# A change to a kernel

A Trainium2 kernel in raw Bass. Each change is traced through the code before it is run; then its result is given, and at the end why.

## The inputs

From the reference program:

~~~python
kernel_name = 'mk_seq_preln_d2_jaxref_r8_327f8a'
~~~

The reference program's inputs, by name, type and shape:

~~~text
L0_attn_h: float32 [4, 1024, 128]
L0_attn_W0: float32 [128, 384]
L0_attn_W1: float32 [128, 384]
L0_ffn_router_w: float32 [128, 8]
L0_ffn_router_b: float32 [8]
L0_ffn_W1: float32 [8, 128, 512]
L0_ffn_b1: float32 [8, 512]
L0_ffn_W2: float32 [8, 512, 128]
L0_ffn_b2: float32 [8, 128]
L1_attn_rms1_w: float32 [128]
L1_attn_rms2_w: float32 [128]
L1_attn_in_proj_w: float32 [512, 128]
L1_attn_conv_w: float32 [256, 4]
L1_attn_conv_b: float32 [256]
L1_attn_x_proj_w: float32 [40, 256]
L1_attn_dt_proj_w: float32 [256, 8]
L1_attn_dt_proj_b: float32 [256]
L1_attn_A_log: float32 [256, 16]
L1_attn_D_skip: float32 [256]
L1_attn_out_proj_w: float32 [128, 256]
L1_attn_fc1_w: float32 [256, 128]
L1_attn_fc1_b: float32 [256]
L1_attn_fc2_w: float32 [256, 256]
L1_attn_fc2_b: float32 [256]
L1_attn_fc3_w: float32 [128, 256]
L1_attn_fc3_b: float32 [128]
L1_ffn_wqkv: float32 [2, 128, 1536]
L1_ffn_q_scale: float32 [2, 64]
L1_ffn_k_scale: float32 [2, 64]
L1_ffn_wo: float32 [2, 512, 128]
L1_ffn_ln_g: float32 [2, 128]
L1_ffn_ln_b: float32 [2, 128]
L1_ffn_w1: float32 [2, 128, 682]
L1_ffn_b1: float32 [2, 682]
L1_ffn_w2: float32 [2, 341, 128]
L1_ffn_b2: float32 [2, 128]
~~~

## The kernel

This version passes the check below. Parts that the changes do not touch are left out, as marked.

~~~python
from collections import namedtuple
from contextlib import ExitStack
import numpy as np
import concourse.bass as bass
from concourse import mybir
F32 = mybir.dt.float32
BF16 = mybir.dt.bfloat16
U32 = mybir.dt.uint32
ACT = mybir.ActivationFunctionType
ALU = mybir.AluOpType
AX_X = mybir.AxisListType.X
P = 128
SEQS = 4
T = 1024
CH = 512
CHUNKS = T // CH
ALL = SEQS * T
EPS_LN = 1e-5
EPS_RMS = 1e-6
PRIME = 2
def done(t):
    return t + 1 + PRIME
# ... lines 23 to 36 left out
def semaphores(ctx, nc, stage, names):
    made = [nc.alloc_semaphore(f"{stage}_{n}") for n in names.split()]
# ... lines 39 to 51 left out
def layer_norm(nc, mem, name, source, into, shifted=False, rms_into=None, loads=(), arriving=None):
    centre, mean = mem["centre"], mem["mean"]
    AHEAD = 4
# ... lines 55 to 58 left out
    with ExitStack() as ctx:
        def sb(what, shape):
            return ctx.enter_context(nc.sbuf_tensor(f"{name}_{what}", shape, F32))
        kinds = 1 if rms_into is None else 2
        square = sb("square", [P, AHEAD, CH])
        log = sb("log", [P, AHEAD, kinds, CH])
        rstd = sb("rstd", [P, AHEAD, kinds, CH])
        hs = sb("shifted", [P, SEQS, 1 + T]) if shifted else None
        bank = [ctx.enter_context(nc.psum_tensor(f"{name}_bank{n}", [P, CH], F32)) for n in range(8)]
        loaded, moved, centred, squared, variance, logged, rooted, through = semaphores(
# ... lines 69 to 156 left out
def return_and_norm(ctx, nc, mem, name, bank, source, into, rms_into):
    centre, mean, ident = mem["centre"], mem["mean"], mem["ident"]
    returned = mem["returned"]
    RING = 4
    CHUNKS_IN = ALL // CH
    square = mem["u"][:, 0, 0:ALL // 2].rearrange("p (n c) -> p n c", n=RING)
    log = mem["u"][:, 1].rearrange("p (n k c) -> p n k c", n=RING, k=2)
    rstd = mem["z"][:, 0].rearrange("p (n k c) -> p n k c", n=RING, k=2)
    back, added, centred, squared, variance, logged, rooted, through = semaphores(
# ... lines 166 to 227 left out
def min_gru(ctx, nc, mem, dram):
    x = mem["x"]
    LAYERS = ((0, 0), (1, 2))
    def sb(name, shape, dt=F32):
        return ctx.enter_context(nc.sbuf_tensor(f"gru_{name}", shape, dt))
# ... lines 233 to 237 left out
    cand, update, keep, gate, value, scan, mix = (
        of.rearrange("p (l k c) -> p l k c", l=2, k=2) for of in (
            mem["u"][:, 0, 0:ALL // 2], mem["u"][:, 0, ALL // 2:], mem["u"][:, 1, 0:ALL // 2], mem["u"][:, 1, ALL // 2:],
            mem["z"][:, 1, 0:ALL // 2], mem["z"][:, 1, ALL // 2:], mem["dt"][:, 1, ALL // 2:]))
# ... lines 242 to 355 left out
E = 8
PARTS = 4
TOKEN_TILES = ALL // P
PER = CH // P
GROUP = 4
PAIR = 2
# ... lines 362 to 364 left out
SMALL = 10
# ... lines 366 to 368 left out
REGION = ALL + P
SPARE_BLOCKS = BLOCKS - TOKEN_TILES
def gru_and_experts(nc, mem, dram):
    with ExitStack() as ctx:
        def sb(name, shape):
            return ctx.enter_context(nc.sbuf_tensor(f"moe_{name}", shape, F32))
# ... lines 375 to 378 left out
             "edge": sb("edge", [P, E, TOKEN_TILES])}
        loads = [(w["router"][:], dram["router_w"]), (w["router_b"][:], dram["router_b"].partition_broadcast(P)),
# ... lines 381 to 392 left out
def experts(ctx, nc, mem, dram, w, loads, gru):
    x, mean, ident, centre = mem["x"], mem["mean"], mem["ident"], mem["centre"]
    LAST_CHUNK = 2 * SEQS - 1
    def sb(name, shape, dt=F32):
        return ctx.enter_context(nc.sbuf_tensor(f"moe_{name}", shape, dt))
    w1, w2, b1, b2, router, router_b, order, before, ones, index, numbers, edge = (w[name] for name in (
        "w1", "w2", "b1", "b2", "router", "router_b", "order", "before", "ones", "index", "numbers", "edge"))
    square, centred = (mem["dt"][:, 0, n * PAIR * CH:(n + 1) * PAIR * CH].rearrange("p (k c) -> p k c", k=PAIR)
                       for n in range(2))
    power = sb("power", [P, PAIR * PER])
# ... lines 403 to 452 left out
    small, later = semaphores(ctx, nc, "moe", "small later")
# ... lines 454 to 615 left out
    def _(act):
        for name in "columns act".split():
            act.sem_inc(s[name], PRIME)
        def squared(p, k):
            t = FRONTS[p][k]
            act.wait_ge(s["centred"], t + 1)
# ... lines 622 to 625 left out
            nc.scalar.activation(centred[:, t % 2], of[:], ACT.Copy).then_inc(s["squared"], 1)
        def varied(p):
# ... lines 628 to 632 left out
            nc.scalar.activation(power[:, 0:tiles(p)], of_variance(p), ACT.Ln, bias=EPS_LN).then_inc(s["varied"], 1)
# ... lines 634 to 681 left out
        for b in range(0, PAIRS):
# ... lines 683 to 685 left out
            for m in range(2 * GROUP):
                i = b * 2 * GROUP + m
                act.wait_ge(s["up"], done(i))
                act.wait_ge(s["down"], freed(i))
                for c in range(PARTS):
                    last = nc.scalar.activation(hidden[:, m % 2, c], bank[2 + m % 2][:, c * P:(c + 1) * P],
# ... lines 692 to 697 stand in the diff
        def scatter(p, k, first, last):
            t = FRONTS[p][k]
            pool.wait_ge(s["cleared_tile"], 1)
            pool.wait_ge(s["rows"], t + 1)
# ... lines 702 to 734 left out
    def _(dve):
# ... lines 736 to 741 left out
        def ready():
            dve.wait_ge(small, 16 * SMALL)
# ... lines 744 to 748 left out
        def choose(p):
# ... lines 750 to 755 left out
            nc.vector.tensor_tensor(logits, of_logits(p), rstd[:, p % 2, 0:n].unsqueeze(2).broadcast_to([P, n, E]),
                                    ALU.mult).then_inc(s["scaled"], 1)
            dve.wait_ge(s["scaled"], p + 1)
            nc.vector.tensor_tensor(logits, logits, router_b[:].unsqueeze(1).broadcast_to([P, n, E]),
                                    ALU.add).then_inc(s["biased"], 1)
# ... lines 761 to 766 left out
            nc.vector.tensor_tensor(logits, logits, order[:].unsqueeze(1).broadcast_to([P, n, E]),
                                    ALU.mult).then_inc(s["preferred"], 1)
# ... lines 769 to 810 left out
        nc.vector.tensor_tensor(further[:], filled_regions.unsqueeze(2)
                                .broadcast_to([1, E, TOKEN_TILES]), edge[0:1], ALU.is_gt).then_inc(s["fills"], 1)
        dve.wait_ge(s["fills"], 1)
        nc.vector.tensor_reduce(blocks[:], further[:], AX_X, ALU.add).then_inc(s["blocks"], 1)
# ... lines 815 to 824 left out
        nc.vector.tensor_reduce(expert_no[:], passed[:], AX_X, ALU.add).then_inc(s["expert_no"], 1)
        dve.wait_ge(s["expert_no"], 2)
        dve.wait_ge(s["shift"], 1)
        nc.vector.tensor_tensor(passed[:], passed[:], blocks[:].unsqueeze(1).broadcast_to([1, BLOCKS, E]),
                                ALU.mult).then_inc(s["shifted"], 1)
        nc.vector.tensor_scalar(expert_no[:], expert_no[:], float(E - 1), None, ALU.min
                                ).then_inc(s["clipped"], 1)
        dve.wait_ge(s["shifted"], 1)
        nc.vector.tensor_reduce(skipped[:], passed[:], AX_X, ALU.add).then_inc(s["shifted"], 1)
        dve.wait_ge(s["clipped"], 1)
        nc.vector.tensor_copy(block_expert[:], expert_no[:]).then_inc(s["block_expert"], 1)
        dve.wait_ge(s["shifted"], 2)
        nc.vector.tensor_tensor(block_start[:], skipped[:], slots_before[0:1], ALU.add).then_inc(s["start"], 1)
        dve.wait_ge(s["block_expert"], 1)
        dve.wait_ge(later, 16 * (len(loads) - SMALL))
# ... lines 840 to 858 left out
        def result(b, g):
            dve.wait_ge(s["emptied"], freed(b * 2 + g))
            dve.wait_ge(s["down"], done(b * 2 * GROUP + g * GROUP + GROUP - 1))
            nc.vector.tensor_tensor(out_rows[:, g], bank[4 + g][:].rearrange("p (j d) -> p j d", j=GROUP),
                                    b2_now[:, g * GROUP:(g + 1) * GROUP], ALU.add).then_inc(s["out"], 1)
# ... lines 864 to 875 left out
        dve.wait_ge(s["emptied"], freed(2 * PAIRS - 1))
        for of, first in ((5, 0), (4, GROUP // 2)):
            dve.wait_ge(s["down"], done(BLOCKS - GROUP + first + GROUP // 2 - 1))
            blocks_of = slice(first, first + GROUP // 2)
# ... lines 880 to 887 stand in the diff
        "centred spread_squared variance spread_logged rooted ready operands")
STATES = 16
CHUNK_STEPS = STATES
ALL_STEPS = 2 * SEQS * STATES
# ... lines 892 to 896 left out
AHEAD, BEHIND = 2, 4
def up_to(n, each=1):
    return (n + 1) * each
# ... lines 900 to 905 left out
MAMBA = (("dbc_w", "dbc_w", [P, 2, P], F32), ("out_w", "out_w", [P, 2, P], F32),
         ("rms_w", "rms1", [P, 1], F32), ("conv_w", "conv_w", [P, 2, 4], F32), ("conv_b", "conv_b", [P, 2], F32),
         ("skip", "skip", [P, 2], F32), ("a_log", "a_log", [P, 2, STATES], F32), ("dt_w", "dt_w", [P, 2 * P], F32),
         ("unit", "unit", [P, 1], F32))
def mamba_weights(ctx, nc):
    return {name: ctx.enter_context(nc.sbuf_tensor(f"ssm_{name}", shape, dt)) for name, _, shape, dt in MAMBA}
# ... lines 912 to 914 left out
def home(ctx, nc):
    return {name: ctx.enter_context(nc.sbuf_tensor(f"home_{name}", [P, 2, ALL], F32)) for name in ("dt", "u", "z")}
def mamba_and_attention(nc, mem, dram):
    ident, branch = mem["ident"], mem["branch"]
    x, mean, centre = mem["x"], mem["mean"], mem["centre"]
    RING = 4
    B_RING = 3
    C0, DA0, Y0, W0, W1 = 1, 2, 4, 6, 7
    with ExitStack() as ctx:
        ring = ExitStack()
        def kept(name, shape):
            return ctx.enter_context(nc.sbuf_tensor(f"ssm_{name}", shape, F32))
        def sb(name, shape, dt=F32):
            return ring.enter_context(nc.sbuf_tensor(f"ssm_{name}", shape, dt))
        dt, u, z = mem["dt"], mem["u"], mem["z"]
        x0 = dt[:, 0]
        in_w = dt[:, 1, 0:4 * P]
        dbc_w, out_w, rms_w, conv_w, conv_b, skip, a_log, dt_w, unit = (mem[name] for name, _, _, _ in MAMBA)
# ... lines 933 to 938 left out
        decay = sb("decay", [P, 2, STATES])
# ... lines 940 to 949 left out
        raw = [shared[:, :, k * 2 * CH:k * 2 * CH + 3 + CH] for k in range(CHUNKS)]
# ... lines 951 to 957 left out
        s = dict(zip(SSM.split(), semaphores(ctx, nc, "ssm", SSM)))
        r = dict(zip(SCAN.split(), semaphores(ctx, nc, "scan", SCAN)))
# ... lines 960 to 968 left out
        def real(i):
            return 0 <= i < ALL_STEPS
        def attended(i):
# ... lines 972 to 976 left out
        def _(sp):
            def load_b(i):
                t, n = divmod(i, STATES)
                if real(i - B_RING):
                    sp.wait_ge(r["dbu"], up_to(i - B_RING))
                    sp.wait_ge(b_loaded[i % B_RING], 16 * (i // B_RING))
                if n == 0:
                    sp.wait_ge(b_stored[t % 2], 16 * (2 + t // 2))
                sp.dma_start(b_all[:, i % B_RING], b_rows[n:n + 1, t * CH:(t + 1) * CH].partition_broadcast(P)
                             ).then_inc(b_loaded[i % B_RING], 16)
            for to, name in ((pick, "pick"), (fc1, "fc1"), (fc2, "fc2"), (rms2, "rms2"), (mlp_b, "mlp_b")):
                sp.dma_start(to[:], dram[name]).then_inc(r["weights"], 16)
            for t in range(2 * SEQS):
                sp.wait_ge(s["low"], done(t))
                sp.dma_start(b_rows[:, t * CH:(t + 1) * CH], low[0:2 * STATES, t % 2]).then_inc(b_stored[t % 2], 16)
# ... lines 992 to 1007 stand in the diff
                    a = apart_through(i - 2) - 1
                    if a >= 2:
                        sp.wait_ge(r["seen_apart"], a - 1)
# ... lines 1011 to 1015 left out
                if FROM <= i < FROM + len(loads):
                    to, of = loads[i - FROM]
                    sp.dma_start(to, of).then_inc(r["operands"], 16)
            for to, of in loads[ALL_STEPS + 2 - FROM:]:
# ... lines 1020 to 1023 left out
            for m, n in enumerate(b_loaded):
                sp.wait_ge(n, 16 * len(range(m, ALL_STEPS, B_RING)))
            for n in c_loaded:
                sp.wait_ge(n, 16 * (apart_through(ALL_STEPS - 1) // 2))
# ... lines 1028 to 1044 stand in the diff
                    t = b * 2 + k
                    pe.wait_ge(s["u"], done(t))
                    pe.wait_ge(s["rest1"], freed(t))
                    for half in range(2):
                        last = nc.tensor.matmul(bank[k][:], dbc_w[:, half], u[:, half, cols(t)],
                                                start=half == 0, stop=half == 1)
                    last.then_inc(s["dbc"], 1)
                for k in range(2):
# ... lines 1053 to 1060 left out
                    last.then_inc(s["dtraw"], 1)
# ... lines 1062 to 1064 left out
            for i in range(LAST_STEP + 1):
# ... lines 1066 to 1098 left out
                if t is not None:
# ... lines 1100 to 1102 left out
                    nc.tensor.matmul(bank[W1][:], mean[:], chunk_of(dt[:, 0], t), start=True, stop=True
                                     ).then_inc(r["power"], 1)
                t = posted(i, 5)
                if t is not None:
# ... lines 1107 to 1109 left out
                    pe.wait_ge(r["logged"], up_to(t))
# ... lines 1111 to 1133 left out
                if t is not None:
                    pe.wait_ge(r["x"], up_to(t))
                    nc.tensor.matmul(bank[W1][:], centre[:], chunk_of(x, t), start=True, stop=True
                                     ).then_inc(r["centred"], 1)
                t = posted(i, 15)
                if t is not None:
                    pe.wait_ge(r["spread_squared"], up_to(t))
                    nc.tensor.matmul(bank[W0][:], mean[:], chunk_of(dt[:, 0], t), start=True, stop=True
                                     ).then_inc(r["variance"], 1)
                if i == OPENS + BEHIND:
                    attend.tensor_start()
                if attended(i - BEHIND) is not None:
                    attend.tensor_step(attended(i - BEHIND))
            for g in range(attended_through(LAST_STEP - BEHIND), LAST + 1):
                attend.tensor_step(g)
        @block.scalar
        def _(act):
            for name in "raw tap z u low hi size small dtlog".split():
# ... lines 1152 to 1160 stand in the diff
                    t = b * 2 + k
                    act.wait_ge(s["dbc"], done(t))
                    act.wait_ge(s["dtraw"], freed(t))
                    act.wait_ge(b_stored[k], b * 16 + 16)
                    nc.scalar.activation(low[:, k], bank[k][:], ACT.Identity, bias=unit[:]).then_inc(s["low"], 1)
                    nc.scalar.activation(parts[:, cols(t)], bank[k][:], ACT.Copy).then_inc(s["hi"], 1)
# ... lines 1167 to 1173 stand in the diff
                        nc.scalar.activation(raw[1][:, :, 0:3], raw[0][:, :, CH:CH + 3], ACT.Copy)
                    for half in range(2):
                        last = nc.scalar.activation(raw[k][:, half, 3:3 + CH], bank[4 * k + half][:], ACT.Copy)
                    last.then_inc(s["raw"], 1)
                    act.wait_ge(s["u"], freed(t))
                    for half in range(2):
# ... lines 1180 to 1185 stand in the diff
                else:
                    reduced(0)
                if live(1):
                    act.wait_ge(s["conv"], done(t - 1))
                    act.wait_ge(s["zeroed"], 1)
# ... lines 1191 to 1194 left out
            act.preload_act_table_set("natural_log_exp_and_others")
            for b in range(0, SEQS):
                if b >= 1:
                    reduced(b)
                for k in range(2):
                    t = b * 2 + k
                    act.wait_ge(s["dtraw"], done(t))
# ... lines 1202 to 1204 left out
                    nc.scalar.activation(size[:, k], size[:, k], ACT.Exp, scale=-1.0).then_inc(s["small"], 1)
                    act.wait_ge(s["small"], done(t))
                    nc.scalar.activation(size[:, k], size[:, k], ACT.Ln, bias=1.0).then_inc(s["dtlog"], 1)
            act.wait_ge(s["decay_ready"], 1)
            act.wait_ge(s["dt"], done(2 * SEQS - 1))
            act.wait_ge(s["dtraw"], done(2 * SEQS - 1))
            def log_and_root(t, of, to, logged, rooted):
                at = chunk_of(dt[:, 1], t)
                nc.scalar.activation(at, bank[of][:], ACT.Ln, bias=EPS_RMS if of == W1 else EPS_LN
                                     ).then_inc(logged, 1)
                act.wait_ge(logged, up_to(t))
                nc.scalar.activation(at if to is None else to, at, ACT.Exp, scale=-0.5).then_inc(rooted, 1)
            for i in range(LAST_STEP + 1):
                if real(i - 2):
                    t, n = divmod(i - 2, STATES)
                    for half in range(2):
                        if real(i - 3):
                            act.wait_ge(r[f"state{half}"], up_to(i - 3))
                        nc.scalar.activation(bank[DA0 + half][:], chunk_of(dt[:, half], t), ACT.Exp,
                                             scale=decay[:, half, n:n + 1]).then_inc(r[f"da{half}"], 1)
# ... lines 1225 to 1236 left out
                if t is not None:
                    act.wait_ge(r["power"], up_to(t))
# ... lines 1239 to 1257 left out
                if t is not None:
                    act.wait_ge(r["centred"], up_to(t))
# ... lines 1260 to 1262 left out
                if t is not None:
                    act.wait_ge(r["variance"], up_to(t))
# ... lines 1265 to 1270 left out
        def _(pool):
            def increments(t):
# ... lines 1273 to 1275 left out
                nc.gpsimd.tensor_tensor(dtu[:, t % 2], dt[:, :, t * CH:(t + 1) * CH], u[:, :, t * CH:(t + 1) * CH],
                                        ALU.mult).then_inc(r["dtu"], 1)
            increments(0)
            pool.wait_ge(s["conv"], done(2 * SEQS - 1))
            for i in range(LAST_STEP + 1):
                if real(i):
# ... lines 1282 to 1286 left out
                    pool.wait_ge(b_loaded[i % B_RING], 16 * (i // B_RING + 1))
                    if real(i - RING):
                        pool.wait_ge(r["state1"], up_to(i - RING))
                    nc.gpsimd.tensor_tensor(dbu[:, i % RING], dtu[:, t % 2],
                                            b_all[:, i % B_RING:i % B_RING + 1, :].broadcast_to([P, 2, CH]), ALU.mult
                                            ).then_inc(r["dbu"], 1)
                j = i - 2
                if real(j) and j % STATES in APART:
# ... lines 1295 to 1301 left out
                    nc.gpsimd.tensor_tensor(seen[:, j % 2], state[:, j % RING],
                                            c_all[:, a % 2:a % 2 + 1].broadcast_to([P, 2, CH]), ALU.mult
                                            ).then_inc(r["seen_apart"], 1)
                if attended(i - AHEAD) is not None:
                    attend.gpsimd_step(attended(i - AHEAD))
            for g in range(attended_through(LAST_STEP - AHEAD), LAST + 1):
                attend.gpsimd_step(g)
        @block.vector
        def _(dve):
            for name in "conv0 conv1 conv rest1 mid rest2 parts dt".split():
                dve.sem_inc(s[name], PRIME)
# ... lines 1313 to 1321 stand in the diff
                    dve.wait_ge(s["tap"], done(t))
                    for tap, finished in ((2, "conv0"), (1, "conv1"), (0, "conv")):
                        for half in range(2):
                            at = raw[k][:, half, tap:tap + CH]
                            last = nc.vector.scalar_tensor_tensor(conv[:, k, half], at,
                                                                  conv_w[:, half, tap:tap + 1],
                                                                  conv[:, k, half], ALU.mult, ALU.add)
                        last.then_inc(s[finished], 1)
                        if tap:
                            dve.wait_ge(s[finished], done(t))
            dve.wait_ge(r["weights"], 80)
            nc.vector.tensor_scalar(fc1[:], fc1[:], rms2[:, 0:1], None, ALU.mult).then_inc(r["fc1_folded"], 1)
            for b in range(0, SEQS):
                for k in range(2):
# ... lines 1336 to 1340 left out
                    nc.vector.tensor_scalar(parts[64:128, cols(t)], rest[64:128, k], 1.0, None, ALU.mult).then_inc(s["mid"], 1)
# ... lines 1342 to 1345 left out
                    nc.vector.tensor_scalar(parts[96:128, cols(t)], rest[96:128, k], 1.0, None, ALU.mult).then_inc(s["parts"], 1)
# ... lines 1347 to 1353 left out
            for i in range(LAST_STEP + 1):
# ... lines 1355 to 1389 left out
                if real(j) and j % STATES not in APART:
# ... lines 1391 to 1394 left out
                    nc.vector.tensor_tensor(seen[:, j % 2], state[:, j % RING],
                                            bank[C0][:].unsqueeze(1).broadcast_to([P, 2, CH]),
                                            ALU.mult).then_inc(r["seen"], 1)
# ... lines 1398 to 1403 left out
HEADS = 8
# ... lines 1405 to 1412 left out
LAYERS = 2
PER_LAYER = SEQS * TILES
ALL_TILES = LAYERS * PER_LAYER
PER_CHUNK = CH // TILE
LAYER_CHUNKS = ALL // CH
ALL_CHUNKS = LAYERS * LAYER_CHUNKS
# ... lines 1419 to 1423 left out
def attend_operands(ctx, nc, mem):
    def sb(name, shape, dt=F32):
        return ctx.enter_context(nc.sbuf_tensor(f"ffn_{name}", shape, dt))
# ... lines 1427 to 1452 left out
def attend_loads(mem, dram, layer):
    loads = [(mem["wqkv"][layer], dram["wqkv"][layer]),
# ... lines 1455 to 1461 left out
    for c, (first, size) in enumerate(HID_PARTS):
        loads.append((mem["w2"][0:size, layer, c], dram["w2"][layer, first:first + size]))
    for n, name in enumerate(("q_scale", "k_scale")):
        row = dram[name][layer:layer + 1]
        loads.append((mem["scales"][:, layer, 0, n], row.partition_broadcast(P)))
# ... lines 1467 to 1473 stand in the diff
OPERANDS = 16 * LAYERS * (8 + PARTS_OF_HID + 6)
Attention = namedtuple("Attention", "sync_program tensor_start tensor_step scalar_step gpsimd_step "
                                    "vector_start vector_step")
def attention(ctx, nc, mem, dram, r):
    x, branch, ident, centre, mean = (mem[name] for name in ("x", "branch", "ident", "centre", "mean"))
    def sb(name, shape, dt=F32):
        return ctx.enter_context(nc.sbuf_tensor(f"at_{name}", shape, dt))
    wqkv, wo, turn, scales, w1, w2, ln_g, ln_b, b1, b2 = (mem[name] for name in (
        "wqkv", "wo", "turn", "scales", "w1", "w2", "ln_g", "ln_b", "b1", "b2"))
    qk, square, prob, qT, pT, oT, hidden, normed = (mem[name] for name in (
        "qk", "square", "prob", "qT", "pT", "oT", "hidden", "normed"))
# ... lines 1485 to 1487 left out
    hs2 = sb("hs2", [P, 2, 1 + T])
    direct = sb("direct", [P, TURNED, 2 * INNER])
    crossed = square
    sums = sb("sums", [P, 2, 2 * HEADS])
    floor = sb("floor", [P, 2, 2 * HEADS])
    log = sb("log", [P, 2, 2 * HEADS])
    rnorm = sb("rnorm", [P, 2, 2 * HEADS])
# ... lines 1495 to 1500 left out
    power = sb("power", [P, CH])
    ln = sb("ln", [P, CH])
    rstd = sb("rstd", [P, CH])
    two = ctx.enter_context(nc.psum_tensor("at_two", [P, 2, CH], F32))
    scores = ctx.enter_context(nc.psum_tensor("at_scores", [P, 2, CH], F32))
    one = ctx.enter_context(nc.psum_tensor("at_one", [P, CH], F32))
    glu = [ctx.enter_context(nc.psum_tensor(f"glu_bank{n}", [P, CH], F32)) for n in range(3)]
    GATE_BANK, VALUE_BANK, WO_BANK, VARIANCE_BANK, DOWN_BANK = (1, 2, 0), (2, 0, 2), 1, 2, 0
# ... lines 1509 to 1514 stand in the diff
        return n % TILES == 0
    def chunk_at(g, step):
        c, phase = divmod(g - FIRST - step, PER_CHUNK)
        return c if phase == 0 and 0 <= c < ALL_CHUNKS else None
    def sequence(buffer, c):
        return buffer[:, c // CHUNKS % 2, c % CHUNKS * CH:(c % CHUNKS + 1) * CH]
    def mixes(n):
        return 16 * sum(2 for m in range(n % 2, n + 1, 2) if not opens(m))
    def sync_program():
        def shift(q):
            if q < SEQS:
                sp.wait_ge(r["ready"], up_to(q * CHUNKS + CHUNKS - 1))
            for c in range(q * CHUNKS, (q + 1) * CHUNKS):
                k = c % CHUNKS
# ... lines 1529 to 1534 left out
        sp.wait_ge(s["edge"], 2)
        shift(0)
        for g in range(LAST + 1):
            if real(g) and g % TILES == 3 and g + TILES < ALL_TILES:
                q = g // TILES + 1
                sp.wait_ge(s["hs"], 4 * 16 * q)
                if q >= 2:
                    sp.wait_ge(s["qk_proj"], up_to((q - 1) * TILES - 1))
                if q >= SEQS:
# ... lines 1544 to 1550 stand in the diff
                    sp.wait_ge(s["centred"], up_to((q - 1) * CHUNKS - 1))
                of = chunk_of(branch, c)
                sp.wait_ge(s["hs2"], 32 * c)
                sp.dma_start(hs2[0:64, q % 2, k * CH:(k + 1) * CH], of[0:64]).then_inc(s["hs2"], 16)
                sp.dma_start(hs2[64:128, q % 2, 1 + k * CH:1 + (k + 1) * CH], of[64:128]).then_inc(s["hs2"], 16)
            if real(g) and not opens(g):
                sp.wait_ge(s["v_copied"], up_to(g))
# ... lines 1558 to 1563 left out
            c = chunk_at(g, 7)
# ... lines 1565 to 1570 left out
    def tensor_start():
        pe.wait_ge(r["operands"], OPERANDS)
        for layer in range(LAYERS):
            for m in range(2):
                for p, (first, size) in enumerate(HID_PARTS):
                    at = (layer * 2 + m) * PARTS_OF_HID + p
                    last = nc.tensor.matmul(glu[0][0:size, at:at + 1],
                                            w1[:, layer, m * HID + first:m * HID + first + size],
                                            ln_b[:, layer:layer + 1], start=True, stop=True)
        last.then_inc(s["lb_done"], 1)
    def to_rows(c):
# ... lines 1582 to 1584 left out
        else:
            pe.wait_ge(r["ready"], up_to(2 * SEQS - 1))
        for m in range(4):
            last = nc.tensor.matmul(glu[WO_BANK][:], wo[c // LAYER_CHUNKS][:, m], oT[:, m // 2, m % 2],
# ... lines 1589 to 1603 stand in the diff
        return nc.tensor.matmul(glu[to][0:size, :],
                                w1[:, c // LAYER_CHUNKS, m * HID + first:m * HID + first + size],
                                normed, start=True, stop=True)
    def gates(c):
        pe.wait_ge(s["normed"], up_to(c))
        pe.wait_ge(s["logged"], up_to(c))
        if c == 0:
            pe.wait_ge(s["folded"], 1)
# ... lines 1612 to 1622 left out
    def down(c, parts):
        for p in parts:
            size = HID_PARTS[p][1]
            pe.wait_ge(s["prod"], c * PARTS_OF_HID + max(p, 1) + 1)
            last = nc.tensor.matmul(glu[DOWN_BANK][:], w2[0:size, c // LAYER_CHUNKS, p], hidden[p][0:size],
# ... lines 1628 to 1630 left out
    def tensor_step(g):
        n = g - SCORE
        if real(n):
# ... lines 1634 to 1636 left out
            if real(g - 1):
                pe.wait_ge(s["qk_copied"], up_to(g - 1))
            for half, name in enumerate(("qT", "kT")):
# ... lines 1640 to 1643 left out
                last.then_inc(s[name], 1)
        if chunk_at(g, 4) is not None:
            gates(chunk_at(g, 4))
        if chunk_at(g, 5) is not None:
# ... lines 1648 to 1655 stand in the diff
            at = hs[:, g // TILES % 2, g % TILES * TILE:(g % TILES + 1) * TILE]
            if real(n):
                pe.wait_ge(s["kT_copied"], up_to(n))
            elif real(g - 1):
                pe.wait_ge(s["qk_copied"], up_to(g - 1))
# ... lines 1661 to 1664 left out
            last.then_inc(s["qk_proj"], 1)
            if real(g - OUT):
                pe.wait_ge(s["oT_copied"], up_to(g - OUT))
            elif real(g - 1):
                pe.wait_ge(s["v_copied"], up_to(g - 1))
            nc.tensor.matmul(one[:], at, wqkv[g // PER_LAYER][:, 2 * INNER:], start=True, stop=True
                             ).then_inc(s["v_proj"], 1)
        if chunk_at(g, 0) is not None:
            to_rows(chunk_at(g, 0))
        if chunk_at(g, 1) is not None:
            centring(chunk_at(g, 1))
        if chunk_at(g, 6) is not None:
            down(chunk_at(g, 6), (0, 1))
        if chunk_at(g, 7) is not None:
            down(chunk_at(g, 7), (2,))
        m = g - VALUE
        if real(m):
            pe.wait_ge(s["weighted"], up_to(m))
            if real(g):
                pe.wait_ge(s["qk_copied"], up_to(g))
# ... lines 1685 to 1692 left out
        if real(n):
            pe.wait_ge(s["kT_copied"], up_to(n))
            if real(n - 1):
                pe.wait_ge(s["shifted"], up_to(n - 1))
# ... lines 1697 to 1703 left out
            else:
                pe.wait_ge(s["masked"], n)
# ... lines 1706 to 1730 left out
        if real(n):
            pe.wait_ge(s["pT_copied"], up_to(n))
            if real(g):
                pe.wait_ge(s["v_copied"], up_to(g))
            elif real(n - 1):
# ... lines 1736 to 1750 left out
                            last = nc.tensor.matmul(one[to, at:at + WINDOW],
                                                    values_of[:, n % HELD, h * HEAD:(h + 1) * HEAD],
                                                    pT[:, pair + 4 * odd, q * WINDOW:(q + 1) * WINDOW],
                                                    start=True, stop=True)
# ... lines 1755 to 1761 stand in the diff
        nc.scalar.activation(rstd[:], ln[:], ACT.Exp, scale=-0.5).then_inc(s["rooted"], 1)
    def gelus(c):
        if c >= 1:
            act.wait_ge(s["down"], up_to(c - 1))
        for p, (first, size) in enumerate(HID_PARTS):
            act.wait_ge(s["gates"], c * PARTS_OF_HID + p + 1)
            nc.scalar.activation(hidden[p][0:size], glu[GATE_BANK[p]][0:size, :], ACT.Gelu,
                                 bias=b1[0:size, c // LAYER_CHUNKS, 1, p:p + 1]).then_inc(s["gelu"], 1)
    def squares(g):
        act.wait_ge(s["qk_copied"], up_to(g))
        if real(g - 2):
            act.wait_ge(s["added"], up_to(g - 2))
        nc.scalar.activation(square[g % 2], qk[g % 2], ACT.Square).then_inc(s["square"], 1)
    def scalar_step(g):
# ... lines 1776 to 1800 left out
        if real(n):
            act.wait_ge(s["shifted"], up_to(n))
            nc.scalar.activation(prob[n % 2], prob[n % 2], ACT.Exp).then_inc(s["prob"], 1)
        n = g - SCORE
        if real(n) and n >= 1:
            if n == 1:
                act.wait_ge(s["masks"], 32)
            act.wait_ge(s["shifted"], up_to(n - 1))
            opening = int(opens(n))
            nc.scalar.activation(scores[:].rearrange("p a (h j) -> p (a h) j", h=4),
                                 mask[:, opening:opening + 1].broadcast_to([P, HEADS, TILE]), ACT.Copy
                                 ).then_inc(s["masked"], 1)
        n = g - NORM
        if real(n):
            act.wait_ge(s["floor"], up_to(n))
            nc.scalar.activation(log[:, n % 2], floor[:, n % 2], ACT.Ln, scale=2.0 ** 30
                                 ).then_inc(s["log"], 1)
            act.wait_ge(s["log"], up_to(n))
            if real(n - 2):
                act.wait_ge(s["scaled"], up_to(n - 2))
            nc.scalar.activation(rnorm[:, n % 2], log[:, n % 2], ACT.Exp, scale=-0.5,
                                 bias=float(15 * np.log(2.0))).then_inc(s["rnorm"], 1)
# ... lines 1823 to 1825 left out
        if real(g):
            act.wait_ge(s["qk_proj"], up_to(g))
            if g == 0:
                act.wait_ge(r["ready"], up_to(2 * SEQS - 3))
            if real(g - 2):
                act.wait_ge(s["crossed"], up_to(g - 2))
# ... lines 1832 to 1888 left out
    def tables(layer):
# ... lines 1890 to 1893 left out
    def fold():
        dve.wait_ge(s["lb_done"], 1)
# ... lines 1896 to 1903 left out
        last.then_inc(s["folded"], 1)
    def prods(c, parts):
        for p in parts:
# ... lines 1907 to 1909 left out
            nc.vector.scalar_tensor_tensor(hidden[p][0:size], glu[VALUE_BANK[p]][0:size, :],
                                           b1[0:size, c // LAYER_CHUNKS, 0, p:p + 1], hidden[p][0:size],
                                           ALU.add, ALU.mult).then_inc(s["prod"], 1)
    def leave(c):
# ... lines 1914 to 1917 left out
        else:
            dve.wait_ge(s["hs2"], up_to(c, 32))
        nc.vector.scalar_tensor_tensor(to, glu[DOWN_BANK][:], b2[:, c // LAYER_CHUNKS:c // LAYER_CHUNKS + 1], to,
                                       ALU.add, ALU.add).then_inc(s["branch"], 1)
    def vector_step(g):
        n = g - NORM
        if real(n):
            dve.wait_ge(s["square"], up_to(n))
            nc.vector.tensor_reduce(sums[:, n % 2], square[n % 2].rearrange("p (h d) -> p h d", d=HEAD),
                                    AX_X, ALU.add).then_inc(s["sums"], 1)
            dve.wait_ge(s["sums"], up_to(n))
            if real(n - 2):
                dve.wait_ge(s["log"], up_to(n - 2))
            nc.vector.tensor_scalar(floor[:, n % 2], sums[:, n % 2], 1e-24, None, ALU.max
                                    ).then_inc(s["floor"], 1)
            if real(n - TURNED):
                dve.wait_ge(s["kT"], up_to(n - TURNED))
            if n % PER_LAYER == 0:
                dve.wait_ge(s["tables"], 2 * (n // PER_LAYER + 1))
            table = turn[n // PER_LAYER]
            for m in range(2):
                of = qk[n % 2][:, m * INNER:(m + 1) * INNER].rearrange("p (h d) -> p h d", d=HEAD)
                to = direct[:, n % TURNED, m * INNER:(m + 1) * INNER].rearrange("p (h d) -> p h d", d=HEAD)
                nc.vector.tensor_tensor(
                    to, of, table[:, 0, n % TILES, m:m + 1].broadcast_to([P, HEADS, HEAD]), ALU.mult)
            for half in range(2):
                h0, h1 = 32 * half, 32 * (1 - half)
                for m in range(2):
                    of = qk[n % 2][:, m * INNER:(m + 1) * INNER].rearrange("p (h d) -> p h d", d=HEAD)
                    to = crossed[n % 2][:, m * INNER:(m + 1) * INNER].rearrange("p (h d) -> p h d", d=HEAD)
                    last = nc.vector.tensor_tensor(
                        to[:, :, h0:h0 + 32], of[:, :, h1:h1 + 32],
                        table[:, 1, n % TILES, m:m + 1, h0:h0 + 32].broadcast_to([P, HEADS, 32]), ALU.mult)
            last.then_inc(s["crossed"], 1)
        n = g - EXP
        if real(n):
            dve.wait_ge(s["prob"], up_to(n))
            nc.vector.tensor_reduce(total[:, n % 2], prob[n % 2], AX_X, ALU.add).then_inc(s["total"], 1)
# ... lines 1956 to 1959 left out
        if g == 0:
            tables(1)
            fold()
        c = chunk_at(g, 0)
        if c is not None:
# ... lines 1965 to 1970 stand in the diff
        if chunk_at(g, 6) is not None:
            prods(chunk_at(g, 6), (2,))
        c = chunk_at(g, 3)
        if c is not None:
# ... lines 1975 to 1977 left out
            nc.vector.tensor_tensor(normed, glu[WO_BANK][:], rstd[:], ALU.mult).then_inc(s["normed"], 1)
        if chunk_at(g, 7) is not None:
            leave(chunk_at(g, 7))
        n = g - SCORE
        if real(n):
            dve.wait_ge(s["sim"], up_to(n))
            of = scores[:].rearrange("p a (h j) -> p (a h) j", h=4)
# ... lines 1985 to 1990 left out
            nc.vector.tensor_tensor(prob[n % 2], of,
                                    peak[:, n % 2].unsqueeze(2).broadcast_to([P, HEADS, TILE]),
                                    ALU.subtract).then_inc(s["shifted"], 1)
# ... lines 1994 to 1998 left out
        mem = {name: ctx.enter_context(nc.sbuf_tensor(name, shape, F32)) for name, shape in (
            ("x", [P, ALL]), ("branch", [P, ALL]), ("centre", [P, P]), ("mean", [P, P]), ("ident", [P, P]))}
# ... lines 2001 to 2010 left out
def shape_constants():
    eye = np.eye(P, dtype=np.float32)
    mean = np.full((P, P), 1.0 / P, np.float32)
# ... lines 2014 to 2019 left out
    masked = np.where(own, key > query, query > key)
# ... lines 2021 to 2037 left out
    edge = (np.arange(E)[:, None] * REGION + np.arange(TOKEN_TILES)[None, :] * P).astype(np.float32)
    return {"numbers": numbers, "before": np.triu(np.ones((P, P), np.float32), 1), "index": index, "edge": edge.reshape(1, -1), "ones": np.ones((P, P), np.float32), "order": order, "eye16": eye.astype(bf16), "mask": mask.astype(bf16), "turn": turn, "ident": eye, "unit": (np.arange(P) == 40).astype(np.float32)[:, None], "mean": mean, "centre": eye - mean, "pick": pick.astype(mybir.dt.np(BF16))}
def laid_out(i):
# ... lines 2041 to 2043 left out
    dbc = np.zeros((2 * P, P), x_proj.dtype)
# ... lines 2045 to 2088 left out
def kernel(**inputs):
# ... lines 2090 to 2095 left out
    dram = {k[3:]: nc.dram_tensor(k, v.shape, mybir.dt.from_np(v.dtype), kind="ExternalInput").ap()
# ... lines 2097 to 2101 left out
~~~

## The check

Each version is built for the chip and then run in the instruction-level simulator with its race detector on. The run must end, and the outputs must be finite and agree with the reference within bounds. A version can fail by a data race, a semaphore race, a deadlock, NaN or inf, wrong values, a read of memory that it has not written, or a refusal by the build. The simulator fills memory that was never written with NaN and refuses most reads of bytes that still belong to an earlier tile. The race detector takes semaphore waits and drains, with what follows from them, as order. Queue order serves between TensorE's matmuls and transposes, except in the row-tile case below; on another engine it does not order a compute instruction's write after an earlier compute instruction's read, whatever the distance. It also counts as data races, when nothing orders them, two engines on one PSUM bank and 32-partition quadrant, reads included; two matmuls from different row tiles of one tiling mode into one bank and quadrant; and two Pool instructions in which different Q7 cores both read or both write the same 16 partitions, the cores being counted from each operand's start partition. A wait on an engine's compute instruction covers its earlier compute instructions. Most reads of SBUF or PSUM bytes last written under another tensor's name are refused, padding included.

## Change 1, to the kernel above

~~~diff
--- before.py
+++ after.py
@@ -692,6 +692,9 @@
                                                 ACT.Gelu, bias=b1_now[:, m % 4, c:c + 1])
                 last.then_inc(s["act"], 1)
         returning.scalar_program()
+        act.wait_ge(later, 16 * (len(loads) - SMALL))
+        nc.scalar.activation(mem["a_log"][:], mem["a_log"][:], ACT.Exp)
+        act.preload_act_table_set("silu_and_others")
     @block.gpsimd
     def _(pool):
         pool.sem_inc(s["emptied"], PRIME)
@@ -880,8 +883,10 @@
             nc.vector.tensor_tensor(out_rows[:, 1, blocks_of],
                                     bank[of][:].rearrange("p (j d) -> p j d", j=GROUP)[:, blocks_of],
                                     b2_now[:, GROUP:][:, blocks_of], ALU.add).then_inc(s["out"], 1)
+        in_w = mem["dt"][:, 1, 0:4 * P]
+        nc.vector.tensor_scalar(in_w, in_w, mem["rms_w"][:, 0:1], None, ALU.mult)
         returning.vector_program()
-SSM = ("folded zeroed decay decay_ready uz raw tap z conv0 conv1 "
+SSM = ("zeroed decay_ready u_in uz raw tap z conv0 conv1 "
        "conv u dbc low hi rest1 mid rest2 parts dtraw size small dtlog dt")
 SCAN = ("dtu c da0 da1 dbu state0 state1 carried seen seen_apart y gated out branch "
         "weights fc3 fc1_folded squared power logged rstd normed up hidden0 half hidden1 down x "
@@ -992,16 +997,18 @@
                 if t == 0:
                     for n in range(B_RING):
                         load_b(n)
+                if t == 2:
+                    load_b(B_RING)
             sp.wait_ge(s["dbc"], done(2 * SEQS - 1))
             sp.dma_start(fc3[:], dram["fc3"]).then_inc(r["fc3"], 16)
             loads = attend_loads(mem, dram, 0) + attend_loads(mem, dram, 1)
             FROM = POST + (SEQS - 1) * STATES + 24
             for i in range(ALL_STEPS + 2):
-                if i == B_RING:
+                if i == B_RING + 1:
                     sp.wait_ge(s["dtraw"], done(2 * SEQS - 1))
                     for m in b_stored:
                         sp.wait_ge(m, 16 * (1 + SEQS))
-                if real(i) and i >= B_RING:
+                if real(i) and i > B_RING:
                     load_b(i)
                 if real(i - 2) and (i - 2) % STATES in APART:
                     t, n = divmod(i - 2, STATES)
@@ -1028,17 +1035,17 @@
             attend.sync_program()
         @block.tensor
         def _(pe):
-            for name in "uz dbc dtraw".split():
+            for name in "u_in uz dbc dtraw".split():
                 pe.sem_inc(s[name], PRIME)
-            pe.wait_ge(s["folded"], 1)
             for b in range(0, SEQS):
                 for k in range(2):
                     t = b * 2 + k
                     pe.wait_ge(s["z"], freed(t))
-                    for m in range(4):
+                    for m, made in enumerate((None, "u_in", None, "uz")):
                         last = nc.tensor.matmul(bank[4 * k + m][:], in_w[:, m * P:(m + 1) * P], x0[:, cols(t)],
                                                 start=True, stop=True)
-                    last.then_inc(s["uz"], 1)
+                        if made:
+                            last.then_inc(s[made], 1)
             pe.wait_ge(s["z"], done(2 * SEQS - 2))
             for b in range(0, SEQS):
                 for k in range(2):
@@ -1152,9 +1159,6 @@
                 act.sem_inc(s[name], PRIME)
             for n in b_stored:
                 act.sem_inc(n, 16)
-            act.preload_act_table_set("natural_log_exp_and_others")
-            nc.scalar.activation(decay[:], a_log[:], ACT.Exp).then_inc(s["decay"], 1)
-            act.preload_act_table_set("silu_and_others")
             act.wait_ge(s["zeroed"], 1)
             def reduced(b):
                 for k in range(2):
@@ -1167,7 +1171,7 @@
             def step(b, k, live):
                 t = b * 2 + k
                 if live(0):
-                    act.wait_ge(s["uz"], done(t))
+                    act.wait_ge(s["u_in"], done(t))
                     act.wait_ge(s["conv"], freed(t))
                     act.wait_ge(s["raw"], freed(t + 1))
                     if k == 1:
@@ -1180,6 +1184,7 @@
                         last = nc.scalar.activation(conv[:, k, half], bank[4 * k + half][:], ACT.Identity,
                                                     scale=conv_w[:, half, 3:4], bias=conv_b[:, half:half + 1])
                     last.then_inc(s["tap"], 1)
+                    act.wait_ge(s["uz"], done(t))
                     for half in range(2):
                         last = nc.scalar.activation(z[:, half, cols(t)], bank[4 * k + 2 + half][:], ACT.Silu)
                     last.then_inc(s["z"], 1)
@@ -1313,9 +1318,7 @@
             nc.vector.memset(raw[0][:, :, 0:3], 0.0).then_inc(s["zeroed"], 1)
             for half in range(2):
                 nc.vector.tensor_scalar(skip_w[:, half], ident[:], skip[:, half:half + 1], None, ALU.mult)
-            nc.vector.tensor_scalar(in_w, in_w, rms_w[:, 0:1], None, ALU.mult).then_inc(s["folded"], 1)
-            dve.wait_ge(s["decay"], 1)
-            nc.vector.tensor_scalar(decay[:], decay[:], -1.0, None, ALU.mult).then_inc(s["decay_ready"], 1)
+            nc.vector.tensor_scalar(decay[:], a_log[:], -1.0, None, ALU.mult).then_inc(s["decay_ready"], 1)
             for b in range(0, SEQS):
                 for k in range(2):
                     t = b * 2 + k
@@ -1467,7 +1470,7 @@
         for to, of in ((0, 32), (32, 0)):
             loads.append((mem["scales"][:, layer, 1, n, to:to + 32], row[:, of:of + 32].partition_broadcast(P)))
     return loads
-FFN = ("masked zeroed edge tables lb_done folded v_proj qk_proj v_copied qk_copied square sums floor log rnorm crossed "
+FFN = ("mixed_last masked zeroed edge tables lb_done folded v_proj qk_proj v_copied qk_copied square sums floor log rnorm crossed "
        "added scaled qT kT qT_copied kT_copied sim peak shifted prob total inv weighted pT pT_copied av oT_copied "
        "wo attended centred squared variance logged rooted normed gates gelu values prod down branch summed "
        "masks hs hs2 mixed0 mixed1 stored")
@@ -1509,6 +1512,7 @@
     s = dict(zip(FFN.split(), semaphores(ctx, nc, "ffn", FFN)))
     mixed = (s["mixed0"], s["mixed1"])
     sp, pe, act, pool, dve = nc.sync, nc.tensor, nc.scalar, nc.gpsimd, nc.vector
+    LAST_CHUNK_OF_ALL = ALL_CHUNKS - 1
     def real(n):
         return 0 <= n < ALL_TILES
     def opens(n):
@@ -1544,7 +1548,7 @@
                     sp.wait_ge(s["branch"], up_to((q - SEQS) * CHUNKS + CHUNKS - 1))
                 shift(q)
             c = chunk_at(g, 0)
-            if c is not None:
+            if c is not None and c != LAST_CHUNK_OF_ALL:
                 sp.wait_ge(s["attended"], up_to(c))
                 k, q = c % CHUNKS, c // CHUNKS
                 if q >= 2:
@@ -1589,15 +1593,24 @@
                                     start=m == 0, stop=m == 3)
         last.then_inc(s["wo"], 1)
     def centring(c):
-        pe.wait_ge(s["hs2"], up_to(c, 32))
-        pe.wait_ge(s["attended"], up_to(c))
+        if c == LAST_CHUNK_OF_ALL:
+            pe.wait_ge(s["hs2"], up_to(c - 1, 32))
+            pe.wait_ge(s["mixed_last"], 1)
+            pe.wait_ge(s["attended"], up_to(c))
+        else:
+            pe.wait_ge(s["hs2"], up_to(c, 32))
+            pe.wait_ge(s["attended"], up_to(c))
         nc.tensor.matmul(glu[WO_BANK][:], centre[:], sequence(hs2, c), start=True, stop=True
                          ).then_inc(s["centred"], 1)
+    def variance_bank(c):
+        return scores[:, 1] if c == LAST_CHUNK_OF_ALL else glu[VARIANCE_BANK][:]
     def variance(c):
         pe.wait_ge(s["squared"], up_to(c))
-        if c >= 1:
+        if c == LAST_CHUNK_OF_ALL:
+            pe.wait_ge(s["shifted"], up_to(ALL_TILES - 1))
+        elif c >= 1:
             pe.wait_ge(s["prod"], up_to(c - 1, PARTS_OF_HID))
-        nc.tensor.matmul(glu[VARIANCE_BANK][:], mean[:], power[:], start=True, stop=True
+        nc.tensor.matmul(variance_bank(c), mean[:], power[:], start=True, stop=True
                          ).then_inc(s["variance"], 1)
     def up(c, m, p, to):
         first, size = HID_PARTS[p]
@@ -1648,8 +1661,11 @@
             values(chunk_at(g, 5), (0, 1))
         if chunk_at(g, 6) is not None:
             values(chunk_at(g, 6), (2,))
-        if chunk_at(g, 3) is not None:
-            variance(chunk_at(g, 3))
+        c = chunk_at(g, 3)
+        if c is not None and c != LAST_CHUNK_OF_ALL:
+            variance(c)
+        if chunk_at(g, 2) == LAST_CHUNK_OF_ALL:
+            variance(LAST_CHUNK_OF_ALL)
         if real(g):
             if opens(g):
                 pe.wait_ge(s["hs"], 64 * (g // TILES + 1))
@@ -1755,7 +1771,7 @@
             last.then_inc(s["av"], 1)
     def root(c):
         act.wait_ge(s["variance"], up_to(c))
-        nc.scalar.activation(ln[:], glu[VARIANCE_BANK][:], ACT.Ln, bias=EPS_LN).then_inc(s["logged"], 1)
+        nc.scalar.activation(ln[:], variance_bank(c), ACT.Ln, bias=EPS_LN).then_inc(s["logged"], 1)
         act.wait_ge(s["logged"], up_to(c))
         if c >= 1:
             act.wait_ge(s["normed"], up_to(c - 1))
@@ -1965,6 +1981,12 @@
             at = chunk_of(branch, c)
             dve.wait_ge(s["wo"], up_to(c))
             dve.wait_ge(s["hs"], 64 * (c // CHUNKS + 1))
+            if c == LAST_CHUNK_OF_ALL:
+                k, q = c % CHUNKS, c // CHUNKS
+                dve.wait_ge(s["centred"], up_to((q - 1) * CHUNKS - 1))
+                nc.vector.tensor_tensor(hs2[0:64, q % 2, k * CH:(k + 1) * CH], at[0:64], glu[WO_BANK][0:64, :], ALU.add)
+                nc.vector.tensor_tensor(hs2[64:128, q % 2, 1 + k * CH:1 + (k + 1) * CH], at[64:128],
+                                        glu[WO_BANK][64:128, :], ALU.add).then_inc(s["mixed_last"], 1)
             nc.vector.tensor_tensor(at, at, glu[WO_BANK][:], ALU.add).then_inc(s["attended"], 1)
         if chunk_at(g, 5) is not None:
             prods(chunk_at(g, 5), (0, 1))
~~~

### Trace

1. Hunks in order.
   - Experts, ACT: after `returning.scalar_program()`, a wait on `later`, an in-place Exp on `a_log`, and a silu table preload.
   - Experts, DVE: folds `rms_w` into `in_w` = `dt[:,1,0:512]`.
   - `SSM`: drops `folded` and `decay`, adds `u_in`.
   - SP: `load_b(3)` moves to t == 2, and the long waits move from i == 3 to i == 4.
   - PE: `u_in` after m=1, `uz` after m=3, and the `folded` wait goes.
   - ACT: the decay Exp goes; `u_in` is waited on before tap, `uz` before z.
   - DVE: the fold goes; `decay` comes from `a_log` directly.
   - `FFN`: adds `mixed_last`.
   - Last chunk (15): SP skips its `hs2` DMAs, DVE writes `hs2` itself, `centring` waits differ, variance goes to `scores[:, 1]` one step earlier, and `root` reads that bank.

2. `a_log` and `in_w`. ACT waits `16 * (len(loads) - SMALL)` on `later` before Exp, and DVE has the same wait earlier. The old code read both in the ssm stage with no wait of its own, so the loads belong to the earlier stage. The load list itself is left out. The value is right: `decay` = exp(a_log) * -1.0, shapes [P, 2, 16] on both sides. Neither new write increments anything itself; the block boundary, whose code is not printed, stands between them and their readers in the next block. `a_log` itself already crossed that boundary after its DMA. No fault is shown.

3. `u_in`. PE primes it with 2, and each t adds 1 at m=1. At t=0 ACT waits done(0)=3, at t=7 it waits 10, and 2+8=10. Matmuls complete in program order, so m=0 is covered too. While ACT reads banks 4k and 4k+1, PE writes 4k+2 and 4k+3, which are other banks. z then waits `uz` done(t) before reading those. PE reuses the bank set only after z freed(t).

4. Does `conv` done still protect `in_w` and `x0`? It no longer implies that m=2,3 of t=7 have finished. The DVE write of dt chunk 0 covers `in_w`. It consumes the `size`/`dtlog` results, and ACT makes those in the loop after z(7), which waited for `uz` done(7). The exact dt lines are left out, but the printed `dtlog` chain passes through that wait.

5. `load_b(3)` at t=2 waits `dbu` >= 1 and `b_loaded[0]` >= 16. Can that hang? dbu(0) needs dt(0), all conv, and b_loaded[0]=16, which was issued at t=0. ACT gives dtlog(0) in b=0. Before that it needs only `reduced(0)`, whose `b_stored` bound 16 is primed. `reduced(1)` needs 32 on each, from stores 0 and 1, both issued. `reduced(2)` with k=1 needs 48, from store 3, which SP holds back until dbu(0), but dbu(0) does not need `reduced(2)` on the printed lines. No cycle appears. Row 3, columns 0:512 of `b_rows`, were landed by store 0, which `load_b(0)` waited for at 32.

6. The moved wait at i=4 exposes only a possible `c_all` load at i=3 (j=1). `APART` and the placement of `c_all` are left out, so nothing is decided there.

7. Last chunk, `hs2` geometry: c=15, k=1, q=7, half 1. DVE writes `hs2[0:64,1,512:1024]` and `hs2[64:128,1,513:1025]`, the ranges the DMAs would have written. Column 512 of the upper half comes from chunk 14's DMA (1:513), and `centring` waits `up_to(14, 32)` = 480. The old readers of half 1 are chunks 10 and 11; `centred` up_to(11)=12 covers them. Each add has one SBUF and one PSUM input, with start partitions 0 and 64, which is legal. The reads of `glu[1]` precede `centring`'s write, because PE waits for `attended` 16.

8. Neighbours of the two new adds on DVE. They read `at[0:64]` and `at[64:128]`, where `at = chunk_of(branch, c)`. The next instruction is `nc.vector.tensor_tensor(at, at, glu[WO_BANK][:], ALU.add)`, which writes all of `at`. Is there a wait between? The second add does `.then_inc(s["mixed_last"], 1)`, but the only waiter printed is PE in `centring`. DVE has no `wait_ge(s["mixed_last"], 1)` and no drain. The check states that on an engine other than TensorE queue order does not order a write after an earlier read. The Trainium skill's VectorE page likewise warns that the pipeline DRAIN between DVE ops is a start-to-start gap and not a visibility fence, though its measurements concern read-after-write. So two reads and one write of `branch` bytes in chunk 15 are unordered. This occurs once, at chunk_at(g,0)=15, on every schedule.

9. Does surrounding code close such pairs explicitly? `sums` reads `square`, then `dve.wait_ge(s["sums"], up_to(n))` stands before `crossed` (the same buffer) is written. ACT holds itself with `act.wait_ge(s["raw"], freed(t + 1))` before rewriting `raw`. The new code has nothing equivalent. The waits at the head of the branch (`wo`, `hs`, `centred`) all precede the reads and cannot order what follows them.

10. Variance in `scores[:, 1]`: PE waits `shifted` up_to(63), so the DVE reads of scores are over, and shifted(63) follows the masks ACT wrote. The shape is [P, 512], one bank. `root` waits `variance` 16 before reading it. The wait on `prod` is dropped legitimately, since bank 2 is not written.

11. `hs2` count: SP now stops at 15*32=480. `leave(c)` has `else: dve.wait_ge(s["hs2"], up_to(c, 32))`, which for c=15 would ask for 512. The branch condition is left out, so whether chunk 15 takes the else is unknown. If it did, a hang would follow, but at step 7 of the chunk, well after the unordered adds at step 0.

12. Ranking: the write-after-read on `branch` chunk 15 is certain from printed lines and is met before the possible hang in `leave`. The earlier stages show no fault. The forecast is that the race detector reports the DVE write of `at` against the DVE reads just before it.

Verdict before the run: it fails with a data race (chance of passing: 6 in 100).

### Result

The version failed with a data race.

~~~text
RaceCondition: Single-core race (core 0)
WRITE(branch) without proper synchronization with prior op READ(branch) which is DVE instruction #1746, but this WRITE is only synchronized with DVE instructions through #1745.
Prior Instruction I-18621 : DVE TensorTensor wait:S[ffn_centred]>=12 out=[dt.float32@at_hs2_set+1537:[[2050, 64], [1, 512]]] in=[dt.float32@branch_set+3584:[[4096, 64], [1, 512]], dt.float32@glu_bank1_set:[[512, 64], [1, 512]]] op=AluOpType.add 
Current Instruction I-18623 : DVE TensorTensor out=[dt.float32@branch_set+3584:[[4096, 128], [1, 512]]] in=[dt.float32@branch_set+3584:[[4096, 128], [1, 512]], dt.float32@glu_bank1_set:[[512, 128], [1, 512]]] op=AluOpType.add  update:S[ffn_attended]++1
~~~

## Trying a fix

Step 8 found it: I-18621, DVE #1746, reads `branch` at +3584; I-18623 rewrites those bytes, ordered only through #1745. DVE must wait for `mixed_last` 1 before the whole-width add; counted on the second new add, that wait covers both.

~~~diff
--- before.py
+++ after.py
@@ -1988,4 +1988,5 @@
                 nc.vector.tensor_tensor(hs2[64:128, q % 2, 1 + k * CH:1 + (k + 1) * CH], at[64:128],
                                         glu[WO_BANK][64:128, :], ALU.add).then_inc(s["mixed_last"], 1)
+                dve.wait_ge(s["mixed_last"], 1)
             nc.vector.tensor_tensor(at, at, glu[WO_BANK][:], ALU.add).then_inc(s["attended"], 1)
         if chunk_at(g, 5) is not None:
~~~

Completion of the second add brings `mixed_last` to 1, so both reads of chunk 15 end before the in-place write. The semaphore already exists, its increment precedes the wait, and PE's wait is unchanged, so no cycle arises. The remaining risk is a left-out user of `hs2` that still expects 512 when only 480 arrives, above all the `else` of `leave`. A pass is more likely than that hidden hang. Chance of passing: 80 in 100.

The patched version passed the check.

The run confirms that the added wait cures the reported race, and that the left-out users of `hs2` that the forecast feared do not hang at a count of 480. The patch keeps every part of the change. The run covers the hunks together, proving none alone, and the patched version was not run on a chip.

## Why change 1 failed

The rule comes from the check: on an engine other than TensorE, queue order does not order a write after an earlier read. Before the change the in-place add was the only printed VectorE reader of `branch` at this point, and the copies into `hs2` were DMAs that SP issued after waiting on `attended`, so they read after the write.

Harm on a chip is not shown. The Trainium skill's VectorE page measures stale reads after a write without a semaphore, and says that a next op does not start until the pipe empties, though one that is not held starts earlier. By that page's model the in-place add is held, because the second new add reads SBUF from partition 64 and the in-place add reads it from partition 0; it then starts only when the earlier VectorE instructions have finished. By that model the added wait states an order that the chip would keep anyway; the check takes only waits and drains, with what follows from them, as order here.

The trace in hindsight. The trace's forecast was right, and steps 8 and 9 decided it. The counts hold: `up_to(11)` is 12, 15*32 is 480, and `u_in` reaches 10. Steps 2, 4, 5, 6 and 11 rested partly on left-out lines. The patched version, which differs by one wait, clears those doubts for the simulator, including step 11's possible hang in `leave`, which does not occur.

To carry over. When an instruction on an engine other than TensorE reads bytes that a later instruction of the same engine overwrites, look between them for a wait or a drain that covers the read. The wait may count the reader's own increment or that of a later compute instruction of the engine that comes before the write. A waiter on another engine orders the pair only if the writing engine then waits, before the write, for something that follows that wait.
